# A change to a kernel

A Trainium2 kernel in raw Bass for eight cores. Each change is traced through the code before it is run; then its result is given, and at the end why.

## The inputs

From the reference program:

~~~python
kernel_name = 'mk_decoder_preln_d2_seqx_r4_160f4c'
~~~

The reference program's inputs, by name, type and shape, before any split over the cores:

~~~text
x: float32 [8, 256, 256]
ctx_768: float32 [8, 256, 192]
mask_BxS2_bk0: bool [8, 256]
L0_attn_in_proj_w: float32 [1024, 256]
L0_attn_conv_w: float32 [512, 4]
L0_attn_conv_b: float32 [512]
L0_attn_x_proj_w: float32 [96, 512]
L0_attn_dt_proj_w: float32 [512, 64]
L0_attn_dt_proj_b: float32 [512]
L0_attn_A_log: float32 [512, 16]
L0_attn_D: float32 [512]
L0_attn_conv_w_b: float32 [512, 4]
L0_attn_conv_b_b: float32 [512]
L0_attn_x_proj_w_b: float32 [96, 512]
L0_attn_dt_proj_w_b: float32 [512, 64]
L0_attn_dt_proj_b_b: float32 [512]
L0_attn_A_b_log: float32 [512, 16]
L0_attn_D_b: float32 [512]
L0_attn_out_proj_w: float32 [256, 512]
L0_xattn_ln1_g: float32 [256]
L0_xattn_ln1_b: float32 [256]
L0_xattn_ln2_g: float32 [192]
L0_xattn_ln2_b: float32 [192]
L0_xattn_Wq: float32 [256, 256]
L0_xattn_bq: float32 [256]
L0_xattn_Wk: float32 [192, 256]
L0_xattn_bk: float32 [256]
L0_xattn_Wv: float32 [192, 256]
L0_xattn_bv: float32 [256]
L0_xattn_Wo: float32 [256, 256]
L0_xattn_bo: float32 [256]
L0_ffn_weight: float32 [256, 256]
L1_attn_W_DQ: float32 [256, 32]
L1_attn_b_DQ: float32 [32]
L1_attn_W_UQ: float32 [32, 1024]
L1_attn_b_UQ: float32 [1024]
L1_attn_W_DKV: float32 [256, 32]
L1_attn_b_DKV: float32 [32]
L1_attn_W_UK: float32 [32, 1024]
L1_attn_b_UK: float32 [1024]
L1_attn_W_UV: float32 [32, 1024]
L1_attn_b_UV: float32 [1024]
L1_attn_W_QR: float32 [32, 256]
L1_attn_b_QR: float32 [256]
L1_attn_W_KR: float32 [256, 32]
L1_attn_b_KR: float32 [32]
L1_attn_W_O: float32 [1024, 256]
L1_attn_b_O: float32 [256]
L1_xattn_ln_x_g: float32 [192]
L1_xattn_ln_x_b: float32 [192]
L1_xattn_ln_l_g: float32 [256]
L1_xattn_ln_l_b: float32 [256]
L1_xattn_qn_g: float32 [64]
L1_xattn_kn_g: float32 [64]
L1_xattn_Wq: float32 [256, 256]
L1_xattn_Wkv: float32 [512, 192]
L1_xattn_Wlkv: float32 [512, 256]
L1_xattn_Wo: float32 [256, 256]
L1_xattn_bo: float32 [256]
L1_ffn_U1: float32 [256, 64]
L1_ffn_V1: float32 [64, 1024]
L1_ffn_b1: float32 [1024]
L1_ffn_U2: float32 [1024, 64]
L1_ffn_V2: float32 [64, 256]
L1_ffn_b2: float32 [256]
~~~

## The kernel

This version passes the check below. Parts that the changes do not touch are left out, as marked.

~~~python
from contextlib import ExitStack
import concourse.bass as bass
from concourse import mybir
F32 = mybir.dt.float32
U8 = mybir.dt.uint8
BF16 = mybir.dt.bfloat16
ALU = mybir.AluOpType
ACT = mybir.ActivationFunctionType
AX_X = mybir.AxisListType.X
P = 128
NCORES = 8
SEQ, DM = 256, 256
T = SEQ // P
EPS = 1e-5
BANK = 512
DIN, NSTATE, TAPS, RANK = 512, 16, 4, 64
# ... lines 17 to 22 left out
C_CONVW, C_CONVB, C_D, C_ALOG = 0, CH * TAPS, CH * TAPS + CH, CH * TAPS + 2 * CH
NCOLS = C_ALOG + CH * NSTATE
STEPS = 2 * NSTATE
# ... lines 26 to 35 left out
NH, DK, LAT, ROPE = 8, 128, 32, 32
KEYW = LAT + ROPE + 1
QROW = 64
DH = 64
H1 = DM // DH
FF, LR = 1024, 64
MASKED = -1e30
PAIRS = NH // 2
QUADS = PAIRS + H1
COLS = {}
for _name, _n in (("ln2_g", 2), ("ln2_b", 2), ("lnx_g", 2), ("lnx_b", 2), ("ln1_g", 2), ("ln1_b", 2), ("lnl_g", 2),
                  ("lnl_b", 2), ("bq", 2), ("bk", 2), ("bv", 2), ("qn", 1), ("kn", 1), ("bdq", 1), ("bkv", 1), ("b1", 8),
# ... lines 48 to 52 left out
HEAD = (("ident", (P, P)), ("cols", (P, 2, NCOLS)))
# ... lines 54 to 58 left out
LAYERS = (("wf", (P, 2, DM)), ("w_dq", (P, 2, LAT)), ("w_kv", (P, 2, LAT + ROPE)),
          ("uq_t", (DK, NH, LAT + 1)), ("uk_t", (DK, NH, LAT + 1)), ("uv_t", (DK, NH, LAT)), ("w_o", (DK, NH, DM)),
# ... lines 61 to 92 left out
            view = view.rearrange("p (a b) -> p a b", a=shape[1])
        elif len(shape) == 4:
            view = view.rearrange("p (a b c) -> p a b c", a=shape[1], b=shape[2])
        views[name] = view
        at += n
    return views
def chunks(ap):
    return ap.rearrange("p (c l) -> p c l", c=CH)
SEMAPHORES = """x_in head_in in_x_in in_z_in proj_in_0 proj_in_1 context_in layers_in rows_in mask_in
    c_first_0 c_first_1 c_first_2 c_second_0 c_second_1 c_second_2 c_stored out_stored
    consts pads diag_ready a_exped a_ready
    m_moments m_var m_rstd m_normed m_turned norm_t_saved
    inproj_mm z_mm z_saved conv_first conv_step conv_sum xc_ready xproj_mm xdbl_saved
    bt_mm bt_saved du_turned du_t_saved dt_mm delta_ready du_ready strip
# ... lines 107 to 113 stand in the diff
    pt_act pt_dve pv_mm o_act o_dve out1_mm
    k1l_mm q1_mm v1l_mm v1l_act v1l_dve k_sq q_sq qss_mm k_ss ms rms k1l_normed k1l_turned q1_saved k1l_act k1l_dve
    gamma_ready p5_mm p5_saved h_mm gelu qt_mm qt_saved y_mm""".split()
def decoder_kernel(nc, dram):
    with ExitStack() as stack:
        def sb(name, shape, dt=F32):
            return stack.enter_context(nc.sbuf_tensor(name, shape, dt))
        s = {n: stack.enter_context(nc.semaphore(n)) for n in SEMAPHORES}
        region = {g: sb(f"{g}_sb", [P, group_columns(g)]) for g in GROUPS}
        w = {}
        for g, shapes in GROUPS.items():
            w.update(carve(region[g], shapes))
        ident, cols, in_x, in_z, xp_w, dt_w, out_w = (w[n] for n in "ident cols in_x in_z xp_w dt_w out_w".split())
        lcols, ctx_sb, wk0, wv0, wq0, wq0t, wo0, wkv1 = (w[n] for n in "lcols ctx wk0 wv0 wq0 wq0t wo0 wkv1".split())
        wf, w_dq, w_kv, uq_t, uk_t, uv_t, w_o, fold_q = (w[n] for n in "wf w_dq w_kv uq_t uk_t uv_t w_o fold_q".split())
        wq1, wlkv1, wo1, u1, v1w, u2, v2w = (w[n] for n in "wq1 wlkv1 wo1 u1 v1w u2 v2w".split())
        rows = sb("rows", [P, NROWS])
        mask_u8 = sb("mask_u8", [1, SEQ], U8)
        x_sb = sb("x_sb", [P, T, DM])
        a_exp = sb("a_exp", [P, 2, CH * NSTATE])
# ... lines 134 to 139 stand in the diff
        m_var = sb("m_var_sb", [P, T])
        m_rstd = sb("m_rstd_sb", [P, T])
        m_norm = sb("m_norm", [P, T, DM])
        norm_t = sb("norm_t", [P, 2, SEQ])
        xc_region = sb("xc_region", [P, 2 * W])
        xc = [xc_region[:, d * W:(d + 1) * W].rearrange("p (c l) -> p c l", c=CH) for d in range(2)]
        xdbl = sb("xdbl", [P, 2, SEQ])
        bt = sb("bt", [P, 2, T, 2 * NSTATE])
        b_region = sb("b_region", [P, NSTATE * SEQ])
        c_rows = b_region[:, 0:NPOOL * SEQ].rearrange("p (n l) -> p n l", n=NPOOL)
        soft_region = sb("soft_region", [P, 5 * W])
        delta_region = sb("delta_region", [P, 4 * W])
        delta, du = ([delta_region[:, (2 * i + d) * W:(2 * i + d + 1) * W] for d in range(2)] for i in range(2))
        inject = sb("inject", [P, INJ, W])
# ... lines 154 to 160 left out
        w_lat = inject[:, 2, 0:2 * (QROW + LAT)].rearrange("p (c n) -> p c n", c=2)
# ... lines 162 to 174 left out
        after_xproj = carve(region["proj"], (("fold_v", (P, 2, DM)), ("q1_sq", (P, 2, SEQ)), ("mask", (P, SEQ))))
        k0_t, v0_t, gq_t, vo = context_kv["k0_t"], context_kv["v0_t"], after_diag["gq_t"], after_diag["vo"]
        k1_t, fold_v, q1_sq, mask = (after_inproj["k1_t"], *(after_xproj[n] for n in ("fold_v", "q1_sq", "mask")))
        mask_rows_bf = mask[:, :].bitcast(BF16)
# ... lines 179 to 186 left out
        stats = sb("stats_sb", [P, T, 6])
        moments = sb("moments_sb", [P, T, 2])
        var = sb("var_sb", [P, T])
        rstd = sb("rstd_sb", [P, T])
# ... lines 191 to 197 left out
        after_sums = carve(ro_region, (("nrm", (P, T, DM)), ("x_t", (P, 2, SEQ)), ("cq", (P, SEQ)), ("kk", (P, SEQ)), ("o_t", (P, 2, SEQ)),
                                       ("q1_t", (P, 2, SEQ)), ("p5_t", (P, SEQ)), ("qt5", (P, SEQ))))
        nrm, x_t, cq, kk, o_t, q1_t, p5_t, qt5 = (after_sums[n] for n in "nrm x_t cq kk o_t q1_t p5_t qt5".split())
        pe_, p_t, h_sb, qh, pe_late = (after_scan[n] for n in "pe p_t h qh pe_late".split())
        gamma = sb("gamma", [P, 1])
# ... lines 203 to 205 left out
        heads_01 = sb("heads_01", [P, 2])
        ckvn = sb("ckvn", [P, T, LAT])
# ... lines 208 to 231 left out
        def col(name, c=0, n=P):
            at = COLS[name][0] + c
            return lcols[0:n, at:at + 1]
# ... lines 235 to 239 left out
        sc_mla = 1.0 / float(DK + ROPE) ** 0.5
        sc_attn1 = float(DH) ** -0.5
# ... lines 242 to 245 left out
        EMPTIED = {min(steps[-1] + DBUF, STEPS - 1): name for name, steps in SPARE_JOBS}
# ... lines 247 to 250 left out
        def _(sp):
            sp.dma_start(x_sb[:, :, :], dram["x"].rearrange("p (t d) -> p t d", t=T)).then_inc(s["x_in"], 16)
# ... lines 253 to 259 left out
            for d in range(2):
# ... lines 261 to 265 left out
                    if d:
                        sp.wait_ge(s["read_pool"], hi)
                    sp.dma_start(c_rows[:, lo:hi, :], src).then_inc(c_in[d][g], 16)
                if d == 0:
                    sp.dma_start(region["context"][:, :], dram["context"]).then_inc(s["context_in"], 16)
                    sp.dma_start(region["layers"][:, :], dram["layers"]).then_inc(s["layers_in"], 16)
                    sp.dma_start(rows[:, :], dram["rows"].partition_broadcast(P).rearrange("p a n -> p (a n)")).then_inc(s["rows_in"], 16)
                    sp.dma_start(mask_u8[:, :], dram["mask"]).then_inc(s["mask_in"], 16)
            for t in range(T):
                sp.wait_ge(s["x_added"], 5 * T + t + 1)
                sp.dma_start(dram["out"].rearrange("p (t d) -> p t d", t=T)[:, t, :], x_sb[:, t, :]).then_inc(s["out_stored"], 16)
            sp.wait_ge(s["out_stored"], 16 * T)
        @block.gpsimd
# ... lines 279 to 284 stand in the diff
            pool.wait_ge(s["head_in"], 16)
            pool.wait_ge(s["m_normed"], T)
            for d in range(2):
                pool.tensor_tensor(d_diag[:, d, :, :], ident.unsqueeze(1).broadcast_to([P, CH, P]),
                                   cols[:, d, C_D:C_D + CH].unsqueeze(2).broadcast_to([P, CH, P]), ALU.mult).then_inc(s["diag_ready"], 1)
            pool.wait_ge(s["a_exped"], 1)
            pool.tensor_scalar(a_neg[:, :, :], a_exp[:, :, :], -1.0, 1.0, ALU.mult, ALU.mult).then_inc(s["a_ready"], 1)
            def soft_times_x(h):
                pool.wait_ge(s["delta_ready"], 2 + h + 1)
                pool.tensor_tensor(half(du[1], h), half(delta[1], h), half(xc_region[:, W:2 * W], h), ALU.mult).then_inc(s["du_ready"], 1)
            def inject_first(h):
                pool.wait_ge(s["du_t_saved"], h + 1)
                for t in range(T):
# ... lines 298 to 311 left out
            def read_out(step):
# ... lines 313 to 317 left out
                if step >= RO:
                    pool.wait_ge(s["y_summed"], step - RO + 1)
# ... lines 320 to 325 left out
            for step in range(STEPS):
                if step + 2 < STEPS and not by_scalar(step + 2):
                    inject_turned(step + 2)
                if step and not by_vector(step - 1):
                    read_out(step - 1)
                if step == 3:
                    soft_times_x(0)
                if step == 5:
                    soft_times_x(1)
                    pool.wait_ge(s["c_moments"], 2 * T)
                    pool.tensor_scalar(c_var[:, :], c_moments[:, :, 1], EPS, 1.0, ALU.add, ALU.mult).then_inc(s["c_var"], 1)
                    pool.wait_ge(s["c_var"], 1)
                    pool.tensor_tensor(c_rstd[:, :], c_var[:, :], half_c[:, 0:T], ALU.pow).then_inc(s["c_rstd"], 1)
            pool.wait_ge(s["layers_in"], 16)
            pool.wait_ge(s["scanned"], counted(STEPS - 1))
            pool.tensor_tensor(buv_rep[:, :, :], ones[:, :].unsqueeze(1).broadcast_to([P, NH, P]),
                               lcols[:, COLS["buv"][0]:COLS["buv"][0] + NH].unsqueeze(2).broadcast_to([P, NH, P]), ALU.mult).then_inc(s["buv_rep"], 1)
# ... lines 343 to 368 stand in the diff
            for head in range(H1 - 1):
                quad = PAIRS + head
                pool.wait_ge(s["rinv"], quad + 1)
                for t in range(T):
                    p_row = pexp_of(quad)[:, t * 2 * SEQ:(t + 1) * 2 * SEQ]
                    pool.tensor_scalar(p_row, p_row, rinv[:, t, head:head + 1], 1.0, ALU.mult, ALU.mult).then_inc(s["p_normed_pool"], 1)
            inverse_root(4)
            add_bias(4, "b2")
        @block.scalar
        def _(act):
            act.preload_act_table_set("exp_and_others")
            act.wait_ge(s["head_in"], 16)
            act.activation(a_exp[:, :, :], cols[:, :, C_ALOG:NCOLS], ACT.Exp).then_inc(s["a_exped"], 1)
# ... lines 382 to 385 left out
            def conv_first(d, c):
                at = PAD * 2 if d else 0
                act.activation(xc[d][:, c, :], xpad[c][:, at:at + SEQ], ACT.Identity, bias=cols[:, d, C_CONVB + c:C_CONVB + c + 1],
                               scale=cols[:, d, C_CONVW + TAPS * c:C_CONVW + TAPS * c + 1]).then_inc(s["conv_first"], 1)
# ... lines 390 to 409 left out
            act.preload_act_table_set("exp_and_others")
            def copy(dst, src, **more):
                return act.activation(dst, src, ACT.Identity if more else ACT.Copy, **more)
            def copy_scaled(dst, src, scale):
                return act.activation(dst, src, ACT.Copy, scale=scale)
            def spare(name):
                act.wait_ge(s["spare_mm"], job(name) + 1)
                if name == "c_turn":
                    for dst, g, b in ((c0_t, "ln2_g", "ln2_b"), (c1_t, "lnx_g", "lnx_b")):
                        for c in range(2):
                            n = CK[c]
                            last = copy(dst[0:n, c, :], SPARE[0:n, c * SEQ:(c + 1) * SEQ], scale=col(g, c, n), bias=col(b, c, n))
# ... lines 422 to 424 left out
                elif name in ("k0", "v0"):
                    dst, bias = {"k0": (k0_t, "bk"), "v0": (v0_t, "bv")}[name]
                    for e in range(2):
                        last = copy(dst[:, e, :], SPARE[:, e * SEQ:(e + 1) * SEQ], bias=col(bias, e))
                elif name == "gq":
                    act.wait_ge(s["gq_scaled"], 1)
                    for c in range(2):
                        last = act.activation(gq_t[:, c, :], SPARE[:, c * SEQ:(c + 1) * SEQ], ACT.Copy, scale=g_sc[:, c:c + 1])
                elif name == "qb":
                    for e in range(2):
                        last = copy(qb[:, e:e + 1], SPARE[:, e:e + 1], bias=col("bq", e))
                elif name == "kb":
                    last = act.activation(kb_row[:, :], SPARE[0:1, 0:SEQ], ACT.Copy, scale=sc_attn0)
# ... lines 438 to 455 left out
            for step in range(STEPS):
# ... lines 457 to 462 left out
                if step == 9:
                    act.wait_ge(s["c_shifted"], 1)
                    for t in range(T):
                        copy(c_norm[:, t, :], ctx_sb[:, t, :], scale=c_rstd[:, t:t + 1], bias=c_shift[:, t:t + 1]).then_inc(s["c_normed"], 1)
                if n < DBUF:
                    act.wait_ge(s["strip"], DBUF * d + n + 1)
                if step >= DBUF:
                    act.wait_ge(s["scanned"], counted(step - DBUF))
                for c in range(CH):
                    at = c * NSTATE + state_of(step)
                    if n == 0 and c % 2 == 0:
                        act.wait_ge(s["delta_ready"], 2 * d + c // 2 + 1)
                    last = act.activation(chunks(decay[step % DBUF])[:, c, lo:hi], chunks(delta[d])[:, c, lo:hi], ACT.Exp,
                                          scale=a_neg[:, d, at:at + 1])
                    if step == 0 and c % 2:
                        last.then_inc(s["decay_ready"], 1)
                if step:
                    last.then_inc(s["decay_ready"], 1)
            act.preload_act_table(ACT.Silu)
# ... lines 482 to 493 stand in the diff
            def turned(n, g=None, b=None):
                act.wait_ge(s["turned"], T * n + 1)
                if g is None:
                    act.activation(x_t[:, :, 0:P], BK[4][:, 0:2 * P].rearrange("p (c k) -> p c k", c=2), ACT.Copy).then_inc(s["turned_act"], 1)
                else:
                    act.activation(x_t[:, 0, 0:P], BK[4][:, 0:P], ACT.Identity, scale=col(g), bias=col(b))
                    act.activation(x_t[:, 1, 0:P], BK[4][:, P:2 * P], ACT.Identity, scale=col(g, 1), bias=col(b, 1)).then_inc(s["turned_act"], 1)
            def exps(quad, sp, n, keys):
                if quad >= PAIRS:
                    act.wait_ge(s["max_scaled"], quad - PAIRS + 1)
                if 2 <= quad < PAIRS + 2:
                    act.wait_ge(s["p_turned"], quad - 1)
                for r in range(n):
                    if quad < PAIRS:
                        act.wait_ge(s["maxed"], T * quad + r // 2 + 1)
                    c, h = (r // 2, 2 * quad + r % 2) if quad < PAIRS else (r, quad - PAIRS)
                    scale = 1.0 if quad < PAIRS else q_rms[:, c, h:h + 1]
                    act.activation(pexp_of(quad)[:, r * keys:(r + 1) * keys], sp[:, r * keys:(r + 1) * keys], ACT.Exp, scale=scale,
                                   bias=negm_of(quad)[:, r:r + 1], accum_out=rsum[:, c, h:h + 1]).then_inc(s["pexp"], 1)
            def heads_out(quads):
                act.wait_ge(s["pv_mm"], quads)
                act.activation(o_t[:, 0, :], BK[6][:, 0:SEQ], ACT.Copy).then_inc(s["o_act"], 1)
            turned(0)
            for c in range(T):
                act.wait_ge(s["max0"], c + 1)
                act.activation(pe_[:, 0, c * SEQ:(c + 1) * SEQ], BK[c][:, 0:SEQ], ACT.Exp,
# ... lines 520 to 533 stand in the diff
            act.wait_ge(s["kones"], 4)
            act.wait_ge(s["lat_mm"], 1)
            act.activation(cq[QROW:QROW + LAT, :], BK[3][QROW:QROW + LAT, 0:SEQ], ACT.Identity,
                           bias=lcols[QROW:QROW + LAT, COLS["bdq"][0]:COLS["bdq"][0] + 1]).then_inc(s["cq_saved"], 1)
            def head_saved(q):
                act.wait_ge(s["head_mm"], q + 1)
                act.activation(qh[:, 2 * q:2 * q + 2, :], half(D[3], q % 2).rearrange("p (h n) -> p h n", h=2), ACT.Copy,
                               scale=sc_mla).then_inc(s["head_saved"], 1)
            def quad_turned(quad):
                act.wait_ge(s["p_turned"], quad + 1)
                if quad >= 2:
                    act.wait_ge(s["pv_mm"], quad - 1)
                act.activation(p_t[:, quad % 2, 0:BANK], turned_in(quad)[:, 0:BANK], ACT.Copy).then_inc(s["pt_act"], 1)
            act.wait_ge(s["rinv0"], 1)
            head_saved(0)
            head_saved(1)
            exps(0, D[0], 4, SEQ)
            head_saved(2)
            exps(1, D[1], 4, SEQ)
            head_saved(3)
            for q in range(PAIRS):
                quad_turned(q)
# ... lines 556 to 561 stand in the diff
            act.wait_ge(s["q1_mm"], 1)
            act.activation(q1_sq[:, :, :].rearrange("p c n -> p (c n)"), BK[7], ACT.Square).then_inc(s["q_sq"], 1)
            act.wait_ge(s["gamma_ready"], 1)
            act.activation(q1_t[:, :, :].rearrange("p c n -> p (c n)"), BK[7], ACT.Copy, scale=gamma[:, 0:1]).then_inc(s["q1_saved"], 1)
            act.wait_ge(s["v1l_mm"], 1)
            act.activation(v1[:, 2, :], BK[4][:, SEQ:2 * SEQ], ACT.Copy).then_inc(s["v1l_act"], 1)
            act.wait_ge(s["k1l_turned"], 1)
            act.activation(k1_t[:, 0, SEQ:2 * SEQ], BK[4][:, 0:SEQ], ACT.Copy).then_inc(s["k1l_act"], 1)
            exps(PAIRS, HEAD_BANKS[0], 2, 2 * SEQ)
            exps(PAIRS + 1, HEAD_BANKS[1], 2, 2 * SEQ)
            exps(PAIRS + 2, HEAD_BANKS[2], 2, 2 * SEQ)
            quad_turned(PAIRS)
            exps(PAIRS + 3, HEAD_BANKS[3], 2, 2 * SEQ)
            for h in range(1, H1):
# ... lines 576 to 578 left out
            turned(4)
            act.wait_ge(s["p5_mm"], 1)
            act.activation(p5_t[:, :], BK[2][:, 0:SEQ], ACT.Copy).then_inc(s["p5_saved"], 1)
            for i, m in enumerate(H_CHUNKS):
                act.wait_ge(s["h_mm"], i + 1)
                act.activation(h_sb[:, m, :], H_BANKS[i][:, 0:SEQ], ACT.Gelu_apprx_tanh,
                               bias=col("b1", m)).then_inc(s["gelu"], 1)
# ... lines 586 to 588 left out
        def _(pe):
# ... lines 590 to 605 left out
            def turn_rows(banks, src, width=DM):
                for c in range(2):
                    n = min(P, width - c * P)
                    for t in range(T):
                        at = c * SEQ if banks[0] is banks[1] else 0
                        last = pe.transpose(banks[c][0:n, at + t * P:at + (t + 1) * P], src[:, t, c * P:c * P + n], ident[:, :])
# ... lines 612 to 615 left out
            for c in range(2):
                for t in range(T):
                    pe.wait_ge(s["m_normed"], t + 1)
                    last = pe.transpose(BK[6 + c][:, t * P:(t + 1) * P], m_norm[:, t, c * P:(c + 1) * P], ident[:, :])
# ... lines 620 to 641 left out
            def b_turned(d):
# ... lines 643 to 645 left out
                for t in range(T):
                    at = (d * T + t) * 2 * NSTATE
                    last = pe.transpose(SPARE[:, at:at + 2 * NSTATE], xdbl[RANK:RANK + 2 * NSTATE, d, t * P:(t + 1) * P],
                                        ident[RANK:RANK + 2 * NSTATE, RANK:RANK + 2 * NSTATE])
# ... lines 650 to 680 left out
            def spare_whole(name):
# ... lines 682 to 686 left out
                elif name == "qb":
                    for e in range(2):
                        for c in range(2):
                            last = pe.matmul(SPARE[:, e:e + 1], wq0[:, c, e * P:(e + 1) * P], col("ln1_b", c), start=c == 0, stop=c == 1)
# ... lines 691 to 716 left out
            def c_row(step):
# ... lines 718 to 721 left out
                pe.matmul(CB[:, 0:SEQ], ident[RANK:RANK + 2 * NSTATE, at:at + 1].broadcast_to([2 * NSTATE, P]),
                          xdbl[RANK:RANK + 2 * NSTATE, step // NSTATE, :], start=True, stop=True).then_inc(s["c_mm"], 1)
            def du_turn(d, h, bank):
                for t in range(T):
                    for i in range(2):
                        last = pe.transpose(bank[:, t * 2 * P + i * P:t * 2 * P + (i + 1) * P], chunks(du[d])[:, 2 * h + i, t * P:(t + 1) * P], ident[:, :])
                return last
            def injected(step, lo, hi):
                for c in range(lo, hi):
                    for t in range(T):
                        last = pe.transpose(INJECT[step % 2][:, c * SEQ + t * P:c * SEQ + (t + 1) * P],
                                            inject[:, step % INJ, t * DIN + c * P:t * DIN + (c + 1) * P], ident[:, :])
# ... lines 734 to 744 left out
            def summed(step, t):
                for c in range(CH):
                    last = pe.matmul(half(Y, t)[:, c * P:(c + 1) * P], chunks(readout[:, step % RO, :])[:, c, t * P:(t + 1) * P], ident[:, :],
                                     start=False, stop=step == STEPS - 1, is_transpose=True, skip_group_check=True)
                return last
            def sum_step(step):
# ... lines 751 to 756 left out
                last.then_inc(s["y_summed"], 1)
# ... lines 758 to 782 left out
            for step in range(STEPS):
                if step + 1 < STEPS:
# ... lines 785 to 796 left out
            for step in range(STEPS - LAG, STEPS - 1):
                sum_step(step)
            for t in range(T):
                pe.wait_ge(s["read_dve"], made_before(STEPS, True) + t)
                summed(STEPS - 1, t).then_inc(s["y_summed"], 1)
            spare_whole("ternary")
            for t in range(T):
                pe.wait_ge(s["gated"], t + 1)
                for c in range(CH):
                    last = pe.transpose(half(D[2], t)[:, c * P:(c + 1) * P], gated_t[:, t * DIN + c * P:t * DIN + (c + 1) * P], ident[:, :])
                last.then_inc(s["gated_turned"], 1)
            for t in range(T):
                if t == 0:
                    pe.wait_ge(s["gated_act"], 1)
                else:
                    pe.wait_ge(s["gated_dve"], 1)
                for c in range(CH):
                    last = pe.matmul(BK[2 + t][:, 0:DM], gated[:, t, c, :], out_w[:, c, :], start=c == 0, stop=c == CH - 1)
# ... lines 815 to 821 stand in the diff
            def tile_turned(n, t):
                if t == 0:
                    pe.wait_ge(s["turned_act"], n + 1)
                else:
                    pe.wait_ge(s["turned_dve"], n + 1)
            pe.wait_ge(s["spare_saved"], len(JOBS))
            rows_times(SPARE, c1_t, wkv1, kp=CK).then_inc(s["k1c_mm"], 1)
            for t in range(T):
                pe.matmul(BK[t][:, 0:SEQ], ones[0:1, :], kb_row[:, :], start=True, stop=False, skip_group_check=True)
            turn(0)
            keep_warm(2, BK[2])
            for t in range(T):
                tile_turned(0, t)
# ... lines 835 to 845 left out
            for c in range(T):
                pe.wait_ge(s["exp0"], c + 1)
                for k in range(2):
                    last = pe.transpose(BK[6 + k][:, c * P:(c + 1) * P],
                                        pe_[:, 0, c * SEQ + k * P:c * SEQ + (k + 1) * P], ident[:, :])
# ... lines 851 to 862 left out
            for h in range(NH):
                at = h % 4 * LAT
                last = pe.matmul(BK[6][at:at + LAT, h // 4 * DM:(h // 4 + 1) * DM], uv_t[:, h, :], w_o[:, h, :], start=True, stop=True)
            last.then_inc(s["fold_mm"], 1)
            pe.wait_ge(s["x_added"], 2 * T)
            for h in range(NH):
                at = h * (LAT + 1)
                last = pe.matmul(BK[2][QROW:QROW + LAT + 1, at:at + LAT + 1], uq_t[:, h, :], uk_t[:, h, :], start=True, stop=True)
# ... lines 871 to 894 left out
            for t in range(T):
                tile_turned(2, t)
                for c in range(2):
                    last = pe.matmul(BK[3][0:QROW + LAT, t * P:(t + 1) * P], w_lat[:, c, :], x_t[:, c, t * P:(t + 1) * P], start=c == 0, stop=c == 1)
            last.then_inc(s["lat_mm"], 1)
            def head(q):
                if q >= 2:
                    pe.wait_ge(s["head_saved"], q - 1)
                for hh in range(2):
                    last = pe.matmul(half(D[3], q % 2)[:, hh * SEQ:(hh + 1) * SEQ], fold_q[:, 2 * q + hh, :], cq[:, :], start=True, stop=True)
                last.then_inc(s["head_mm"], 1)
            def score(q):
# ... lines 907 to 909 left out
                for c in range(T):
                    for hh in range(2):
                        at = (c * 2 + hh) * SEQ
                        last = pe.matmul(D[q % 2][:, at:at + SEQ], qh[:, 2 * q + hh, c * P:(c + 1) * P], kk[:, :], start=True, stop=True)
                    last.then_inc(s["scored"], 1)
            def turn_p(quad, n, keys):
# ... lines 916 to 921 left out
                for r in range(n):
# ... lines 923 to 928 left out
                    c, hh = r // (n // 2), r % (n // 2)
                    for kc in range(keys // P):
                        at = (hh * (keys // P) + kc) * SEQ + c * P
                        last = pe.transpose(turned_in(quad)[:, at:at + P], pexp_of(quad)[:, r * keys + kc * P:r * keys + (kc + 1) * P], ident[:, :])
                last.then_inc(s["p_turned"], 1)
            def values(q):
# ... lines 935 to 938 left out
                for kc in range(2):
                    for hh in range(2):
                        h = 2 * q + hh
                        at = h % 4 * LAT
                        last = pe.matmul(BK[6 + h // 4][at:at + LAT, 0:SEQ], ckvn[:, kc, :],
                                         p_t[:, q % 2, (hh * 2 + kc) * SEQ:(hh * 2 + kc + 1) * SEQ], start=kc == 0, stop=kc == 1)
# ... lines 945 to 962 left out
            pe.wait_ge(s["kones"], 4)
# ... lines 964 to 967 left out
            for t in range(T):
                last = pe.transpose(BK[5][:, t * LAT:(t + 1) * LAT], kk[0:LAT, t * P:(t + 1) * P], ident[0:LAT, 0:LAT])
# ... lines 970 to 978 left out
            def mask_rows(heads):
                for c in range(T):
                    for h in heads:
                        pe.matmul(HEAD_BANKS[h][:, c * BANK:(c + 1) * BANK], spin[:, 1::2], mask_rows_bf, start=True, stop=False, skip_group_check=True)
            def score1(heads, lo, hi):
                for c in range(T):
                    for h in heads:
                        at = h % 2 * DH
                        last = pe.matmul(HEAD_BANKS[h][:, c * BANK + lo:c * BANK + hi], q1_t[at:at + DH, h // 2, c * P:(c + 1) * P],
                                         k1_t[at:at + DH, h // 2, lo:hi], start=False, stop=True, skip_group_check=True)
# ... lines 989 to 993 left out
            pe.wait_ge(s["head_consts"], 2)
# ... lines 995 to 1005 left out
            pe.wait_ge(s["head_consts"], 4)
            pe.wait_ge(s["q_sq"], 1)
            pe.wait_ge(s["q1_saved"], 1)
            for t in range(T):
                for c in range(2):
                    at = (t * 2 + c) * 2
                    last = pe.matmul(BK[7][:, at:at + 2], q1_sq[:, c, t * P:(t + 1) * P], heads_01[:, :], start=True, stop=True)
# ... lines 1013 to 1029 left out
            def values1(h):
# ... lines 1031 to 1035 left out
                at = h % 2 * DH
                for kc in range(4):
                    last = pe.matmul(BK[6 + h // 2][at:at + DH, 0:SEQ], v1[:, kc, h * DH:(h + 1) * DH],
# ... lines 1039 to 1072 left out
        def _(dve):
# ... lines 1074 to 1078 left out
            for t in range(T):
                dve.bn_stats(m_stats[:, t, :], x_sb[:, t, :]).then_inc(s["m_moments"], 1)
# ... lines 1081 to 1084 left out
            dve.tensor_scalar(m_var[:, :], m_moments[:, :, 1], EPS, None, ALU.add).then_inc(s["m_var"], 1)
            dve.wait_ge(s["m_rstd"], 1)
            for t in range(T):
                dve.tensor_scalar(m_norm[:, t, :], x_sb[:, t, :], m_moments[:, t, 0:1], m_rstd[:, t:t + 1],
                                  ALU.subtract, ALU.mult).then_inc(s["m_normed"], 1)
# ... lines 1090 to 1092 left out
            def conv(d, c, pair):
                for k in range(1, TAPS):
                    at = PAD * 2 - k if d else k
                    for i in range(2):
# ... lines 1097 to 1101 left out
                        dve.scalar_tensor_tensor(out=xc[d][:, c + i, :], in0=xpad[c + i][:, at:at + SEQ], scalar=tap, in1=xc[d][:, c + i, :],
                                                 op0=ALU.mult, op1=ALU.add).then_inc(s["conv_sum" if k == TAPS - 1 else "conv_step"], 1)
# ... lines 1104 to 1133 left out
            def scan_part(step, lo, hi):
                way = slice(None, None, -1) if step >= NSTATE else slice(None)
                dve.tensor_tensor_scan(state[step % HBUF][:, lo:hi][:, way], decay[step % DBUF][:, lo:hi][:, way], INJECT[step % 2][:, lo:hi][:, way], 0.0,
                                       ALU.mult, ALU.add).then_inc(s["scanned"], 1)
# ... lines 1138 to 1153 left out
            def read_out(step):
                dve.wait_ge(s["scanned"], counted(step))
                dve.wait_ge(s["c_mm"], made_before(step + 1, True))
                if step >= RO:
                    dve.wait_ge(s["y_summed"], step - RO + 1)
                dve.tensor_tensor(chunks(readout[:, step % RO, :]), chunks(state[step % HBUF]),
                                  CB[:, 0:SEQ].unsqueeze(1).broadcast_to([P, CH, SEQ]), ALU.mult).then_inc(s["read_dve"], 1)
            for step in range(STEPS):
# ... lines 1162 to 1179 left out
                    dve.wait_ge(s["c_rstd"], 1)
                    dve.scalar_tensor_tensor(out=c_shift[:, :], in0=c_moments[:, :, 0], scalar=-1.0, in1=c_rstd[:, :], op0=ALU.mult,
                                             op1=ALU.mult).then_inc(s["c_shifted"], 1)
            dve.wait_ge(s["scanned"], counted(STEPS - 1))
            dve.wait_ge(s["c_mm"], made_before(STEPS, True))
            dve.wait_ge(s["y_summed"], STEPS - RO)
            for t in range(T):
                k = STEPS - 1
                dve.tensor_tensor(chunks(readout[:, k % RO, :])[:, :, t * P:(t + 1) * P], chunks(state[k % HBUF])[:, :, t * P:(t + 1) * P],
                                  CB[:, t * P:(t + 1) * P].unsqueeze(1).broadcast_to([P, CH, P]), ALU.mult).then_inc(s["read_dve"], 1)
            dve.wait_ge(s["gate_ready"], 2)
            for t in range(T):
                dve.wait_ge(s["y_summed"], STEPS + t)
                dve.scalar_tensor_tensor(out=half(gated_t, t), in0=half(Y, t), scalar=0.5, in1=half(gate, t), op0=ALU.mult,
# ... lines 1194 to 1215 stand in the diff
                                      ALU.mult).then_inc(s["normed"], 1)
                for t in range(T):
                    if add is not None:
# ... lines 1219 to 1233 stand in the diff
                    dve.wait_ge(s[name], done + t + 1)
                    dve.tensor_tensor(x_sb[:, t, :], banks[t][:, 0:DM], x_sb[:, t, :], ALU.add).then_inc(s["x_added"], 1)
                return add
            def turned(n, g=None, b=None):
                dve.wait_ge(s["turned"], T * n + 2)
                if g is None:
                    dve.tensor_copy(x_t[:, :, P:2 * P], BK[5][:, 0:2 * P].rearrange("p (c k) -> p c k", c=2)).then_inc(s["turned_dve"], 1)
                else:
                    dve.tensor_scalar(x_t[:, 0, P:2 * P], BK[5][:, 0:P], col(g), col(b), ALU.mult, ALU.add)
# ... lines 1243 to 1248 stand in the diff
            dve.tensor_scalar(c_ms[:, :], c_ss[:, :], 1.0 / DH, 1e-16, ALU.mult, ALU.max).then_inc(s["c_ms"], 1)
            dve.wait_ge(s["spare_saved"], job("ternary") + 1)
            dve.tensor_scalar(scales[:, 1:2], scales[:, 1:2], 1.0 / (DM * DM), EPS, ALU.mult, ALU.max).then_inc(s["scale_step"], 1)
            dve.wait_ge(s["scale_step"], 1)
            dve.tensor_scalar(scales[:, 2:3], scales[:, 1:2], 0.5, None, ALU.mult).then_inc(s["scale_step"], 1)
            dve.tensor_scalar(scales[:, 3:4], scales[:, 1:2], -0.5, None, ALU.mult).then_inc(s["scale_step"], 1)
            for c in range(T):
                dve.wait_ge(s["score0"], c + 1)
                dve.tensor_reduce(negm[:, 0, c:c + 1], BK[c][:, 0:SEQ], AX_X, ALU.max, negate=True).then_inc(s["max0"], 1)
            flat = wf.rearrange("p c n -> p (c n)")
            dve.wait_ge(s["scale_step"], 3)
            dve.tensor_scalar(tern[:, 1, :], flat, scales[:, 2:3], scales[:, 1:2], ALU.is_gt, ALU.mult).then_inc(s["tern_step"], 1)
            dve.tensor_scalar(tern[:, 2, :], flat, scales[:, 3:4], scales[:, 1:2], ALU.is_lt, ALU.mult).then_inc(s["tern_step"], 1)
# ... lines 1262 to 1266 left out
            k_heads = k1c[:, :, :].rearrange("p t (h d) -> p (t h) d", d=DH)
            dve.tensor_tensor(k_heads, k_heads, c_rms[:, :].unsqueeze(2).broadcast_to([P, 4 * T, DH]), ALU.mult).then_inc(s["k1c_normed"], 1)
            dve.wait_ge(s["tern_step"], 2)
            dve.tensor_tensor(flat, tern[:, 1, :], tern[:, 2, :], ALU.subtract).then_inc(s["tern_ready"], 1)
            dve.wait_ge(s["rinv0"], 1)
            dve.wait_ge(s["x_biased"], 1)
            def add_scaled(t):
                dve.wait_ge(s["out0_mm"], t + 1)
                dve.scalar_tensor_tensor(out=x_sb[:, t, :], in0=BK[2 + t][:, 0:DM], scalar=rinv[:, t, 0:1], in1=x_sb[:, t, :],
                                         op0=ALU.mult, op1=ALU.add).then_inc(s["x_added"], 1)
            layernorm(1, add_scaled)
            turned(1)
# ... lines 1279 to 1281 left out
            dve.tensor_tensor(row("bo"), BK[3][:, 0:DM], row("bo"), ALU.add).then_inc(s["bias_folded"], 1)
            turned(2)
            dve.wait_ge(s["lat_mm"], 1)
            dve.wait_ge(s["kones"], 4)
            dve.tensor_scalar(kk[0:LAT + ROPE, :], BK[3][0:LAT + ROPE, 0:SEQ], col("bkv", 0, LAT + ROPE), None, ALU.add).then_inc(s["kk_saved"], 1)
            dve.wait_ge(s["ckvn_mm"], 1)
            dve.tensor_copy(ckvn[:, :, :].rearrange("p t d -> p (t d)"), BK[5][:, 0:T * LAT]).then_inc(s["ckvn_saved"], 1)
            def quad_max(quad, sp, n):
                if 2 <= quad < PAIRS:
                    dve.wait_ge(s["pexp"], quad_rows(quad - 1))
                if quad < PAIRS:
                    for c in range(T):
                        dve.wait_ge(s["scored"], T * quad + c + 1)
                        rows_ = half(sp, c).rearrange("p (r k) -> p r k", k=SEQ)
                        dve.tensor_reduce(negm_of(quad)[:, 2 * c:2 * c + 2], rows_, AX_X, ALU.max, negate=True).then_inc(s["maxed"], 1)
                else:
                    head = quad - PAIRS
                    dve.wait_ge(s["scored"], T * PAIRS + head + 1)
                    dve.tensor_reduce(negm_of(quad)[:, 0:n], sp.rearrange("p (r k) -> p r k", r=n), AX_X, ALU.max, negate=True).then_inc(s["maxed"], 1)
# ... lines 1301 to 1338 left out
            turned(3, "lnl_g", "lnl_b")
            dve.wait_ge(s["k_sq"], 1)
            dve.tensor_reduce(k_ss[:, :], k_sq[:, :].rearrange("p (a d) -> p a d", d=DH), AX_X, ALU.add).then_inc(s["k_ss"], 1)
            dve.wait_ge(s["k_ss"], 1)
            dve.tensor_scalar(ms[:, 0, :], k_ss[:, :], 1.0 / DH, 1e-16, ALU.mult, ALU.max).then_inc(s["ms"], 1)
            dve.wait_ge(s["rms"], 1)
            dve.tensor_tensor(k_n[:, :, :].rearrange("p t (h d) -> p (t h) d", d=DH), BK[6].rearrange("p (a d) -> p a d", d=DH),
                              rms[:, 0, :].unsqueeze(2).broadcast_to([P, 4 * T, DH]), ALU.mult).then_inc(s["k1l_normed"], 1)
# ... lines 1347 to 1349 left out
            dve.tensor_scalar(ms[:, 1, :], BK[7][:, 0:4 * T], 1.0 / DH, 1e-16, ALU.mult, ALU.max).then_inc(s["ms"], 1)
# ... lines 1351 to 1367 left out
            turned(4)
            dve.wait_ge(s["x_biased"], 4)
            add = adder(BK[4:6], "y_mm")
            for t in range(T):
                add(t)
def quad_rows(quads):
    return 4 * quads if quads <= PAIRS else 4 * PAIRS + 2 * (quads - PAIRS)
def layout(a):
# ... lines 1376 to 1391 left out
    vectors = {
        "ln2_g": f[x0 + "ln2_g"], "ln2_b": f[x0 + "ln2_b"], "lnx_g": f[x1 + "ln_x_g"], "lnx_b": f[x1 + "ln_x_b"],
        "ln1_g": f[x0 + "ln1_g"], "ln1_b": f[x0 + "ln1_b"], "lnl_g": f[x1 + "ln_l_g"], "lnl_b": f[x1 + "ln_l_b"],
        "bq": f[x0 + "bq"], "bk": f[x0 + "bk"], "bv": f[x0 + "bv"], "qn": np.tile(f[x1 + "qn_g"], 2), "kn": np.tile(f[x1 + "kn_g"], 2),
        "bdq": np.concatenate([np.zeros(QROW, f[a1 + "b_DQ"].dtype), f[a1 + "b_DQ"]]), "bkv": np.concatenate([f[a1 + "b_DKV"], f[a1 + "b_KR"]]), "b1": f[f1 + "b1"], "buv": f[a1 + "b_UV"],
# ... lines 1397 to 1399 left out
    fold_r[QROW:QROW + LAT + 1, :, LAT:LAT + ROPE] = w_qr
# ... lines 1401 to 1403 left out
    parts = {
        "ident": np.eye(P, dtype=np.float32), "cols": cols,
# ... lines 1406 to 1415 left out
        "uv_t": f[a1 + "W_UV"].reshape(LAT, NH, DK).transpose(2, 1, 0), "w_o": two(f[a1 + "W_O"]), "fold_q": fold_r,
# ... lines 1417 to 1428 left out
    for b in range(NCORES):
        parts["ctx"] = by_token(f["ctx_768"][b])
        own = {
            "x": by_token(f["x"][b]), "mask": f["mask_BxS2_bk0"][b:b + 1],
# ... lines 1433 to 1448 left out
~~~

## The check

Each version is built for the chip and then run in the instruction-level simulator with its race detector on. The run must end, and the outputs must be finite and agree with the reference within bounds. A version can fail by a data race, a semaphore race, a deadlock, NaN or inf, wrong values, a read of memory that it has not written, or a refusal by the build. The simulator fills memory that was never written with NaN and refuses most reads of bytes that still belong to an earlier tile.

## Change 1, to the kernel above

~~~diff
--- before.py
+++ after.py
@@ -107,7 +107,7 @@
     decay_ready inject_pool inject_act injected scanned c_mm read_dve read_pool y_summed
     spare_mm spare_saved gate_ready gated gated_turned gated_act gated_dve k1c_mm k1c_saved v1c_saved k1c_turned k1c_t_saved outproj_mm
     c_moments c_var c_rstd c_shifted c_normed gq_scaled c_ss c_ms c_rms k1c_normed
-    stats moments var rstd normed turned turned_act turned_dve
+    eps_set stats moments var rstd normed normed_pool turned turned_act turned_dve
     score0 max0 exp0 rinv0 p0_turned p0_act p0_dve out0_mm x_biased x_added ffn0_mm
     buv_rep fold_mm fold_saved bias_folded abs_done scale_step tern_step tern_ready head_consts kones
     w_lat lat_mm cq_saved kk_saved ckvn_mm ckvn_saved head_mm head_saved scored maxed max_scaled pexp rinv p_normed p_normed_pool p_turned
@@ -134,6 +134,7 @@
         a_neg = sb("a_neg", [P, 2, CH * NSTATE])
         d_diag = sb("d_diag", [P, 2, CH, P])
         half_c = sb("half_c", [P, 16])
+        eps_c = sb("eps_c", [P, 2])
         ones = sb("ones", [P, P])
         m_stats = sb("m_stats_sb", [P, T, 6])
         m_moments = sb("m_moments_sb", [P, T, 2])
@@ -279,6 +280,8 @@
         def _(pool):
             pool.memset(half_c[:, :], -0.5).then_inc(s["consts"], 1)
             pool.memset(ones[:, :], 1.0).then_inc(s["consts"], 1)
+            pool.memset(eps_c[:, 0:1], EPS).then_inc(s["eps_set"], 1)
+            pool.memset(eps_c[:, 1:2], EPS * EPS).then_inc(s["eps_set"], 1)
             pool.wait_ge(s["consts"], 2)
             pool.wait_ge(s["m_var"], 1)
             pool.tensor_tensor(m_rstd[:, :], m_var[:, :], half_c[:, 0:T], ALU.pow).then_inc(s["m_rstd"], 1)
@@ -343,26 +346,44 @@
             pool.wait_ge(s["injected"], counted(STEPS - 1))
             pool.tensor_scalar(w_lat[:, :, 0:QROW], w_kv, 1.0, 1.0, ALU.mult, ALU.mult).then_inc(s["w_lat"], 1)
             pool.tensor_scalar(w_lat[:, :, QROW:QROW + LAT], w_dq, 1.0, 1.0, ALU.mult, ALU.mult).then_inc(s["w_lat"], 1)
+            pool.wait_ge(s["y_summed"], STEPS + 1)
+            pool.memset(kk[:, :], 0.0).then_inc(s["kones"], 1)
+            pool.memset(cq[:, :], 0.0).then_inc(s["kones"], 1)
+            pool.memset(mask[:, :], 0.0).then_inc(s["head_consts"], 1)
+            pool.wait_ge(s["kones"], 2)
+            pool.wait_ge(s["head_consts"], 1)
+            pool.memset(kk[LAT + ROPE:KEYW, :], 1.0).then_inc(s["kones"], 1)
+            pool.wait_ge(s["kones"], 3)
+            pool.memset(cq[QROW + LAT:QROW + LAT + 1, :], 1.0).then_inc(s["kones"], 1)
+            pool.wait_ge(s["kones"], 4)
             def inverse_root(n):
                 for t in range(T):
                     pool.wait_ge(s["var"], T * n + t + 1)
                     pool.tensor_tensor(rstd[:, t:t + 1], var[:, t:t + 1], half_c[:, 0:1], ALU.pow).then_inc(s["rstd"], 1)
+                    if t == 0:
+                        normed(n)
+            def normed(n):
+                if n:
+                    pool.wait_ge(s["turned"], T * n)
+                pool.wait_ge(s["rstd"], T * n + 1)
+                pool.tensor_scalar(nrm[:, 0, :], x_sb[:, 0, :], moments[:, 0, 0:1], rstd[:, 0:1], ALU.subtract, ALU.mult).then_inc(s["normed_pool"], 1)
             def add_bias(n, name):
-                pool.wait_ge(s["normed"], T * n + T)
+                pool.wait_ge(s["normed_pool"], n + 1)
+                pool.wait_ge(s["normed"], n + 1)
                 pool.tensor_tensor(x_sb[:, :, :], x_sb[:, :, :], row(name).unsqueeze(1).broadcast_to([P, T, DM]), ALU.add).then_inc(s["x_biased"], 1)
             def rms_root(k):
                 pool.wait_ge(s["ms"], k + 1)
                 pool.tensor_tensor(rms[:, k, :], ms[:, k, :], half_c[:, 0:4 * T], ALU.pow).then_inc(s["rms"], 1)
-            inverse_root(0)
+            normed(0)
             pool.wait_ge(s["c_ms"], 1)
             pool.tensor_tensor(c_rms[:, :], c_ms[:, :], half_c[:, 0:4 * T], ALU.pow).then_inc(s["c_rms"], 1)
             pool.wait_ge(s["rows_in"], 16)
             add_bias(0, "bo0")
-            inverse_root(1)
-            inverse_root(2)
+            normed(1)
+            normed(2)
             pool.wait_ge(s["bias_folded"], 1)
             add_bias(2, "bo")
-            inverse_root(3)
+            normed(3)
             rms_root(0)
             rms_root(1)
             add_bias(3, "bo1")
@@ -482,12 +503,22 @@
             act.wait_ge(s["z_saved"], 2)
             for h in range(2):
                 act.activation(half(gate, h), half(gate, h), ACT.Silu).then_inc(s["gate_ready"], 1)
-            act.preload_act_table_set("exp_and_others")
+            act.preload_act_table_set("natural_log_exp_and_others")
             act.wait_ge(s["layers_in"], 16)
             act.activation(tern[:, 0, :], wf.rearrange("p c n -> p (c n)"), ACT.Abs, accum_out=scales[:, 0:1]).then_inc(s["abs_done"], 1)
             spare("ternary")
             act.wait_ge(s["gated_turned"], 1)
             copy(gated[:, 0, :, :].rearrange("p c k -> p (c k)"), half(D[2], 0)).then_inc(s["gated_act"], 1)
+            def inverse_root(n, t):
+                twice = n in (0, 3)
+                act.wait_ge(s["moments"], T * n + t + 1)
+                act.activation(var[:, t:t + 1], moments[:, t, 1:2], ACT.Ln, scale=1.0 + EPS if twice else 1.0,
+                               bias=eps_c[:, 1:2] if twice else eps_c[:, 0:1]).then_inc(s["var"], 1)
+                act.wait_ge(s["var"], T * n + t + 1)
+                act.activation(rstd[:, t:t + 1], var[:, t:t + 1], ACT.Exp, scale=-0.5).then_inc(s["rstd"], 1)
+            act.wait_ge(s["eps_set"], 2)
+            for t in range(T):
+                inverse_root(0, t)
             act.wait_ge(s["k1c_mm"], 1)
             copy(k1c[:, :, :].rearrange("p t d -> p (t d)"), SPARE)
             act.activation(c_sq[:, :], SPARE, ACT.Square).then_inc(s["k1c_saved"], 1)
@@ -520,14 +551,18 @@
                                bias=negm[:, 0, c:c + 1], accum_out=rsum[:, c, 0:1]).then_inc(s["exp0"], 1)
             act.wait_ge(s["p0_turned"], 1)
             act.activation(p_t[:, 0, 0:SEQ], BK[6][:, 0:SEQ], ACT.Copy).then_inc(s["p0_act"], 1)
+            inverse_root(1, 0)
             act.wait_ge(s["k1c_mm"], 2)
             copy(v1[:, 0:2, :].rearrange("p t d -> p (t d)"), BK[4]).then_inc(s["v1c_saved"], 1)
+            inverse_root(1, 1)
             turned(1)
             act.wait_ge(s["k1c_turned"], 1)
             copy(k1_t[:, :, 0:SEQ], SPARE.rearrange("p (c k) -> p c k", c=2)).then_inc(s["k1c_t_saved"], 1)
             act.wait_ge(s["fold_mm"], 2)
             prod = BK[2][QROW:QROW + LAT + 1, 0:NH * (LAT + 1)].rearrange("p (h n) -> p h n", h=NH)
             act.activation(fold_v[:, :, :].rearrange("p c n -> p (c n)"), BK[6], ACT.Copy).then_inc(s["fold_saved"], 1)
+            for t in range(T):
+                inverse_root(2, t)
             turned(2)
             act.activation(fold_q[QROW:QROW + LAT + 1, :, 0:LAT], prod[:, :, 0:LAT], ACT.Copy).then_inc(s["fold_saved"], 1)
             act.activation(fold_q[QROW:QROW + LAT + 1, :, KEYW - 1:KEYW], prod[:, :, LAT:LAT + 1], ACT.Copy).then_inc(s["fold_saved"], 1)
@@ -556,6 +591,8 @@
                 if q + 2 < PAIRS:
                     exps(q + 2, D[q % 2], 4, SEQ)
             heads_out(PAIRS)
+            for t in range(T):
+                inverse_root(3, t)
             turned(3, "lnl_g", "lnl_b")
             act.wait_ge(s["k1l_mm"], 1)
             act.activation(k_sq[:, :], BK[6], ACT.Square).then_inc(s["k_sq"], 1)
@@ -815,7 +852,10 @@
                 last.then_inc(s["outproj_mm"], 1)
             def turn(n):
                 for t in range(T):
-                    pe.wait_ge(s["normed"], T * n + t + 1)
+                    if t == 0:
+                        pe.wait_ge(s["normed_pool"], n + 1)
+                    else:
+                        pe.wait_ge(s["normed"], n + 1)
                     for c in range(2):
                         last = pe.transpose(BK[4 + t][:, c * P:(c + 1) * P], nrm[:, t, c * P:(c + 1) * P], ident[:, :])
                     last.then_inc(s["turned"], 1)
@@ -1194,22 +1234,7 @@
                                          op1=ALU.mult).then_inc(s["gated"], 1)
             dve.wait_ge(s["gated_turned"], 2)
             dve.tensor_copy(gated[:, 1, :, :].rearrange("p c k -> p (c k)"), half(D[2], 1)).then_inc(s["gated_dve"], 1)
-            dve.memset(kk[LAT + ROPE:P, :], 0.0).then_inc(s["kones"], 1)
-            dve.memset(cq[:, :], 0.0).then_inc(s["kones"], 1)
-            dve.wait_ge(s["kones"], 1)
-            dve.memset(kk[LAT + ROPE:KEYW, :], 1.0).then_inc(s["kones"], 1)
-            dve.wait_ge(s["kones"], 2)
-            dve.memset(cq[QROW + LAT:QROW + LAT + 1, :], 1.0).then_inc(s["kones"], 1)
-            dve.wait_ge(s["mask_in"], 16)
-            dve.memset(mask[:, :], 0.0).then_inc(s["head_consts"], 1)
-            dve.wait_ge(s["head_consts"], 1)
-            dve.tensor_scalar(mask_rows_bf[0:1, 0:SEQ], mask_u8[:, :], 1.0, -MASKED, ALU.subtract, ALU.mult).then_inc(s["head_consts"], 1)
-            for hh in range(2):
-                dve.tensor_reduce(heads_01[:, hh:hh + 1], ident[:, hh * DH:(hh + 1) * DH], AX_X, ALU.add).then_inc(s["head_consts"], 1)
-            dve.scalar_tensor_tensor(out=gamma[:, :], in0=col("qn"), scalar=sc_attn1, in1=col("kn"), op0=ALU.mult,
-                                     op1=ALU.mult).then_inc(s["gamma_ready"], 1)
             def layernorm(n, add=None):
-                twice = n in (0, 3)
                 def normed(t):
                     dve.wait_ge(s["rstd"], T * n + t + 1)
                     dve.tensor_scalar(nrm[:, t, :], x_sb[:, t, :], moments[:, t, 0:1], rstd[:, t:t + 1], ALU.subtract,
@@ -1219,15 +1244,13 @@
                         add(t)
                     dve.wait_ge(s["x_added"], T * n + t + 1)
                     dve.bn_stats(stats[:, t, :], x_sb[:, t, :]).then_inc(s["stats"], 1)
-                    if t == T - 1:
-                        if n:
-                            dve.wait_ge(s["turned"], T * n)
-                        normed(0)
                     dve.wait_ge(s["stats"], T * n + t + 1)
                     dve.bn_aggr(moments[:, t, :], stats[:, t, :]).then_inc(s["moments"], 1)
-                    dve.wait_ge(s["moments"], T * n + t + 1)
-                    dve.tensor_scalar(var[:, t:t + 1], moments[:, t, 1:2], 1.0 + EPS if twice else 1.0, EPS * EPS if twice else EPS,
-                                      ALU.mult, ALU.add).then_inc(s["var"], 1)
+                    if n == 4:
+                        dve.wait_ge(s["moments"], T * n + t + 1)
+                        dve.tensor_scalar(var[:, t:t + 1], moments[:, t, 1:2], 1.0, EPS, ALU.mult, ALU.add).then_inc(s["var"], 1)
+                if n:
+                    dve.wait_ge(s["turned"], T * n)
                 normed(1)
             def adder(banks, name, done=0):
                 def add(t):
@@ -1243,6 +1266,13 @@
                     dve.tensor_scalar(x_t[:, 1, P:2 * P], BK[5][:, P:2 * P], col(g, 1), col(b, 1), ALU.mult, ALU.add).then_inc(s["turned_dve"], 1)
             layernorm(0, adder(BK[2:4], "outproj_mm"))
             turned(0)
+            dve.wait_ge(s["mask_in"], 16)
+            dve.wait_ge(s["head_consts"], 1)
+            dve.tensor_scalar(mask_rows_bf[0:1, 0:SEQ], mask_u8[:, :], 1.0, -MASKED, ALU.subtract, ALU.mult).then_inc(s["head_consts"], 1)
+            for hh in range(2):
+                dve.tensor_reduce(heads_01[:, hh:hh + 1], ident[:, hh * DH:(hh + 1) * DH], AX_X, ALU.add).then_inc(s["head_consts"], 1)
+            dve.scalar_tensor_tensor(out=gamma[:, :], in0=col("qn"), scalar=sc_attn1, in1=col("kn"), op0=ALU.mult,
+                                     op1=ALU.mult).then_inc(s["gamma_ready"], 1)
             dve.wait_ge(s["k1c_saved"], 1)
             dve.tensor_reduce(c_ss[:, :], c_sq[:, :].rearrange("p (a d) -> p a d", d=DH), AX_X, ALU.add).then_inc(s["c_ss"], 1)
             dve.wait_ge(s["c_ss"], 1)
~~~

### Trace

1. Hunks in order.
- Semaphores `eps_set` and `normed_pool` added.
- `eps_c` [P,2] fp32 added: 8 bytes per partition.
- Pool: two memsets of `eps_c`.
- Pool: memsets of `kk`, `cq`, `mask` moved in behind `y_summed` >= STEPS + 1. `inverse_root` now serves only n = 4, and a new `normed(n)` writes `nrm[:, 0, :]`. `add_bias` waits change.
- Scalar: table set becomes `natural_log_exp_and_others`. `inverse_root(n, t)` (Ln, then Exp) writes `var` and `rstd` for n = 0..3 at five places.
- PE: `turn` waits `normed_pool` for tile 0 and `normed` for tile 1.
- DVE: the constants block leaves its old place. `layernorm` keeps only `normed(1)` and makes `var` only for n = 4. The mask row, `heads_01` and `gamma` follow `turned(0)`.

2. New operands. `eps_c[:, 0:1]` is a [P,1] fp32 SBUF bias, legal for ScalarE. Both columns are filled by Pool, and Scalar waits `eps_set` >= 2 before the first Ln. The pool `tensor_scalar` uses `x_sb`, `moments`, `rstd` and `nrm`, all SBUF, so no PSUM reaches GpSimd. The Ln argument is var + 1e-5, or var·1.00001 + 1e-10. It is the old sum, and exp(-0.5·ln v) equals v^-0.5. The Trainium skill's page on ScalarE puts Ln and Exp together in the named set and the cheap functions in every set. Its 165-ulp exp error is about 1e-5 relative, small for a layer norm.

3. Does `y_summed` reach 33? `sum_step` covers steps 0..30, giving 31. The last step adds one per tile, giving 32 and 33. STEPS + 1 = 33, so the wait is reachable. It means that PE has finished reading `readout`, whose region holds `nrm`, `cq` and `kk`. Pool owes no printed work to PE or DVE before that point: its `read_out`, `buv_rep` and `w_lat` all come earlier.

4. Constants on Pool. `kk` and `cq` zeros bring `kones` to 2. The wait for 2 precedes `kk[64:65]` = 1 (3), and the wait for 3 precedes `cq[96:97]` = 1 (4). The memset of `kk` now also covers partitions 0..63, which DVE writes in `kk_saved`. DVE waits `kones` >= 4 first, Scalar waits 4 before `cq[64:96]`, and PE waits 4. The overlap is ordered on all three.

5. `mask` and `head_consts`. Pool's memset gives 1. DVE waits 1, then gives 2, 3, 4, and PE waits 2 and 4. Could a DVE increment stand in for Pool's? DVE increments only after it has seen 1, so no. `mask` lies in the proj region. Formerly it was cleared after `gated_turned` >= 2; now it may be cleared before the gated transposes. If gated data shared those bytes or those of `kk` or `cq`, this would race. The definitions of `gated_t` and `gate` are left out. What is printed of the proj region is `fold_v`, `q1_sq` and `mask`, whose writers are all later. Nothing printed shows a conflict.

6. Counts on `moments`, `var` and `rstd`. For n = 0, DVE gives `moments` 1, 2; Scalar waits 1, gives `var` 1, waits it, and gives `rstd` 1, then 2. For n = 2 the values are 5, 6. For n = 3 they are 7, 8. For n = 4, DVE gives `var` 9, 10 and Pool gives `rstd` 9, 10. Can the change of writer mix increments? DVE issues `var` 9 only after its n = 3 `normed(1)` waited `rstd` >= 8, which follows Scalar's `var` 8. Pool issues `rstd` 9 only after `var` 9. Each handover is ordered.

7. `normed` counts. DVE now gives one per norm, so `normed` = n + 1, and `normed_pool` is likewise n + 1. `turn(0)` waits 1 and 1; `turn(2)` waits 3 and 3; `turn(4)` waits 5 and 5. `add_bias(0)` waits 1 and 1, `add_bias(3)` waits 4 and 4. The printed users agree. Pool at n = 4 gives `rstd` 9, then calls `normed(4)`, which waits `turned` >= 8 and `rstd` >= 9; both are reachable before its t = 1 trip.

8. Pool's read of `x_sb[:, 0, :]` and `moments[:, 0]` against DVE's next overwrite. The read is ordered after the producers by `rstd` <- `moments` <- `x_added`. For n = 0 the next writer is `add_scaled(0)`, and DVE waits `x_biased` >= 1, which Pool gives after `normed_pool` >= 1. For n = 1 the next addition waits for the feed-forward product, made from `x_t`, filled after `turned` 3, which PE gives after `normed_pool` 2. The same chain covers n = 2 and 3. For n = 0 to 2 `rstd[:, 0]` is protected by it too, since Scalar's next write waits for the next `moments`.

9. `nrm[:, 0, :]` overwrite. Pool waits `turned` >= T·n (2 at n = 1, 8 at n = 4), so PE has transposed both old tiles. DVE keeps the same wait for tile 1. For `moments[:, 1]`, DVE's own read is covered by `rstd` T·n + 2, behind Scalar's wait on `moments`. For `var`, Scalar's next Ln follows a `moments` value that DVE gives only after the previous `rstd` pair.

10. Scalar order: does a new wait close a cycle?
- n = 0: `moments` 1, 2 need `outproj_mm`, which needs `gated_act` (given just before) and `gated_dve`. PE emits the projection before `k1c_mm`.
- n = 1, t = 0 stands before the copy that gives `v1c_saved`. It needs `out0_mm` 1, thus `p0_act` (given just before), and `x_biased` 1, which Pool gives after norm 0 and `c_ms`; `c_ms` follows `k1c_saved`, already given. Whether PE waits `v1c_saved` before the first `out0_mm` is in lines left out, and this wait is the one place where a cycle could hide. That copy feeds `v1`, needed only by the later head values.
- n = 2 stands after `fold_saved` 1 and directly before `turned(2)`, which depended on the same moments. n = 3 stands directly before `turned(3)` in the same way.

11. PSUM. Tile 0 may now be transposed into `BK[4]` while DVE still adds tile 1. For norm 0 that add reads `BK[3]`, and for norm 1 `BK[3]` too: other banks. At norm 1 Scalar's `v1` copy reads `BK[4]`. In the passing code the pool/DVE chain to `turn(1)` did not pass through that copy, so its ordering must come from a PE wait in lines left out, which the diff leaves alone. Banks of the `adder` calls for norms 2, 3 and 4 are left out. Nothing printed shows a collision.

12. The moved DVE constants. `gamma`, `heads_01` and the mask row have late PE and Scalar readers, each with a wait (`gamma_ready` 1, `head_consts` 2 and 4). DVE reaches them after `turned(0)`, which waits on PE only; PE's waits for `head_consts` come far later. No cycle arises.

13. Weighing. No fault is found in printed lines. The riskiest new access is Pool's read of `x_sb[:, 0, :]` and write of `nrm[:, 0, :]`. It is closed by `pool.wait_ge(s["turned"], T * n)`, the `rstd` wait and the `normed_pool` wait in `add_bias`. What stays open is the hidden order around `v1c_saved` and where the gated buffers lie. The forecast is a pass.

Verdict before the run: it passes the check (chance of passing: 80 in 100).

### Result

The version passed the check.

## Why change 1 passed

A near version failed with a data race:

~~~text
RaceCondition: Single-core race (core 0)
WRITE(x_sb) without proper synchronization with prior op READ(x_sb) which is Pool instruction #92, but this WRITE is only synchronized with Pool instructions through #91.
Prior Instruction I-270 :  PL TensorScalarPtr wait:S[rstd]>=5 out=[dt.float32@ro_region_set:[[3072, 128], [1, 256]]] in=[dt.float32@x_sb_set:[[512, 128], [1, 256]], dt.float32@moments_sb_set:[[4, 128], [1, 1]], dt.float32@rstd_sb_set:[[2, 128], [1, 1]]] op0=AluOpType.subtract reverse0=False op1=AluOpType.mult reverse1=False apply_transpose=False is_tensor_scalar_addr=False is_scalar_tensor_tensor=False is_tensor_tensor_scan=False negate_second_output=False  update:S[normed_pool]++1
[cut]
~~~

From that version to this one:

~~~diff
--- before.py
+++ after.py
@@ -369,4 +369,5 @@
                 pool.tensor_scalar(nrm[:, 0, :], x_sb[:, 0, :], moments[:, 0, 0:1], rstd[:, 0:1], ALU.subtract, ALU.mult).then_inc(s["normed_pool"], 1)
             def add_bias(n, name):
+                pool.wait_ge(s["normed_pool"], n + 1)
                 pool.wait_ge(s["normed"], n + 1)
                 pool.tensor_tensor(x_sb[:, :, :], x_sb[:, :, :], row(name).unsqueeze(1).broadcast_to([P, T, DM]), ALU.add).then_inc(s["x_biased"], 1)
~~~

The riskiest point is on Pool. `normed(2)` reads `x_sb[:, 0, :]`, and `add_bias(2, "bo")` then rewrites all of `x_sb`. DVE now makes only tile 1, so `pool.wait_ge(s["normed"], n + 1)` says nothing about Pool's own tile 0. `pool.wait_ge(s["normed_pool"], n + 1)` holds the write until that read has completed.

The near version lacks only that line. Its message names the read: `wait:S[rstd]>=5` is T * 2 + 1, so n = 2, updating `normed_pool`. The writer is not named, but the added line delays only `add_bias`, and after `normed(2)` the next write of `x_sb` is `add_bias(2, "bo")`. Pool's waits there were `bias_folded` 1 and `normed` 3. DVE gives `bias_folded` before `turned(2)`, and gives `normed` after `rstd` 6, a Scalar count; neither depends on `normed_pool` 3.

Norms 0 and 3 had another guard: `c_ms` and `ms` come after DVE's `turned(0)` and `turned(3)`, which follow PE's wait on `normed_pool`. Norm 4 has a detour of its own: Pool issues the `ALU.pow` for tile 1, which gives `rstd` 10, after its read in `normed(4)`, and DVE waits `rstd` 10 before it gives `normed` 5. Only norm 2 was without one among the norms that call `add_bias`.

The deciding rule is read from the message and the repair together: a Pool write must be synchronized with an earlier Pool read of the same bytes, and program order was not counted. Before the change, `add_bias` waited `T * n + T` on `normed`, and DVE made both tiles, so one count covered both reads.

On a chip. No chip run of this version is shown, and a pass in the simulator leaves that open.

The trace in hindsight. The forecast was right. Steps 7, 8 and 13 cite the `normed_pool` wait in `add_bias`, which decides it, but never test it as a guard between two Pool instructions.

Step 8 is false twice. "For n = 0 the next writer is `add_scaled(0)`": the next writer of `x_sb` is Pool's `add_bias(0, "bo0")`. "The same chain covers n = 2 and 3": there the next writers are `add_bias(2, "bo")` and `add_bias(3, "bo1")`, held by `normed_pool` 3 and 4.

Steps 5, 10 and 11 rested on left-out lines: the place of the gated buffers, a PE wait around `v1c_saved`, and the guard on `BK[4]`. The pass settles these for the simulator: no deadlock and no reported race.

To carry over. When part of a loop's work moves to the engine that later overwrites its input, check that the overwrite waits on the moved part's own semaphore for every call, since a detour through other engines may protect some calls and not others.
